# Separate completion semaphores for the attention-output and residual-row loads, and a later point for the second batch of residual rows

A Trainium2 kernel in raw Bass, reviewed for correctness before it was run.

## The reference

~~~python
import numpy as np
import jax
import jax.numpy as jnp
def _softmax(x, axis=-1):
    return jax.nn.softmax(x, axis=axis)
def _gelu(x):
    return jax.nn.gelu(x, approximate=True)
def _silu(x):
    return jax.nn.silu(x)
def _sigmoid(x):
    return jax.nn.sigmoid(x)
def _layernorm(x, axis=-1, eps=1e-05):
    m = jnp.mean(x, axis=axis, keepdims=True)
    v = jnp.var(x, axis=axis, keepdims=True)
    return (x - m) / jnp.sqrt(v + eps)
def _scatter_add(tgt, idx, src, axis=0):
    return tgt.at[idx].add(src)
def _segment_sum(src, seg, n):
    return jax.ops.segment_sum(src, seg, n)
kernel_name = 'mk_seq_postln_d1_jaxref_r4_554610'
def setup_inputs(seed: int=0):
    np.random.seed(seed)
    _w = jnp.asarray
    def _L0_attn_setup():
        import jax, jax.numpy as jnp
        import numpy as np
        NUM_HEADS = 16
        ROPE_BASE = 10000.0
        QK_GAIN_INIT = 12.0
        EPS = 1e-06
        ROPE_MASK = jnp.asarray(np.tile([1.0, 0.0], NUM_HEADS // 2), dtype=jnp.float32)
        def _rope_cos_sin(seqlen, head_dim, dtype):
            half = head_dim // 2
            inv_freq = ROPE_BASE ** (-jnp.arange(0, half, dtype=jnp.float32) / half)
            theta = jnp.arange(seqlen, dtype=jnp.float32)[:, None] * inv_freq[None, :]
            return (jnp.cos(theta).astype(dtype), jnp.sin(theta).astype(dtype))
        def _apply_rope(t, cos, sin):
            d2 = t.shape[-1] // 2
            t1, t2 = (t[..., :d2], t[..., d2:])
            c = cos[None, :, None, :]
            s = sin[None, :, None, :]
            return jnp.concatenate([t1 * c - t2 * s, t1 * s + t2 * c], axis=-1)
        def _unit_norm(t):
            return t * jax.lax.rsqrt(jnp.sum(t * t, axis=-1, keepdims=True) + EPS)
        key = jax.random.key(seed)
        k0, k1, k2 = jax.random.split(key, 3)
        B, S, Dm = (2, 512, 512)
        x = jax.random.normal(k0, (B, S, Dm), dtype=jnp.float32)
        w_qkv = jax.random.normal(k1, (Dm, 3 * Dm), dtype=jnp.float32) * Dm ** (-0.5)
        w_out = jax.random.normal(k2, (Dm, Dm), dtype=jnp.float32) * Dm ** (-0.5)
        q_gain = jnp.full((NUM_HEADS,), QK_GAIN_INIT, dtype=jnp.float32)
        return {'x': x, 'w_qkv': w_qkv, 'w_out': w_out, 'q_gain': q_gain}
    _L0_attn_in = _L0_attn_setup()
    def _L0_ffn_setup():
        import jax, jax.numpy as jnp
        import numpy as np
        B, S, D = (4, 128, 512)
        E, K, H = (8, 2, 352)
        HS = 2 * 352
        ALPHA = 0.001
        W_SCALE = 0.02
        def _moe_forward(hidden_states, gate_w, w_gate, w_up, w_down, sw_gate, sw_up, sw_down):
            b, s, d = hidden_states.shape
            x = hidden_states.reshape(-1, d)
            T = x.shape[0]
            logits = x @ gate_w
            scores = jax.nn.softmax(logits, axis=-1)
            topk_w, topk_idx = jax.lax.top_k(scores, K)
            mask = jax.nn.one_hot(topk_idx, E, dtype=scores.dtype).sum(axis=1)
            ce = mask.mean(axis=0)
            Pi = scores.mean(axis=0)
            aux_loss = (Pi * ce * E).sum() * ALPHA
            comb = jnp.zeros((T, E), dtype=x.dtype)
            comb = comb.at[jnp.arange(T)[:, None], topk_idx].add(topk_w)
            g = jax.nn.silu(jnp.einsum('td,edh->teh', x, w_gate)) * jnp.einsum('td,edh->teh', x, w_up)
            routed = jnp.einsum('teh,ehd,te->td', g, w_down, comb)
            shared = jax.nn.silu(x @ sw_gate) * (x @ sw_up) @ sw_down
            out = (routed + shared).reshape(b, s, d)
            return (out, aux_loss)
        key = jax.random.key(seed)
        ks = jax.random.split(key, 8)
        rn = lambda k, sh: jax.random.normal(k, sh, dtype=jnp.float32)
        return {'hidden_states': rn(ks[0], (B, S, D)), 'gate_w': rn(ks[1], (D, E)) * W_SCALE, 'w_gate': rn(ks[2], (E, D, H)) * W_SCALE, 'w_up': rn(ks[3], (E, D, H)) * W_SCALE, 'w_down': rn(ks[4], (E, H, D)) * W_SCALE, 'sw_gate': rn(ks[5], (D, HS)) * W_SCALE, 'sw_up': rn(ks[6], (D, HS)) * W_SCALE, 'sw_down': rn(ks[7], (HS, D)) * W_SCALE}
    _L0_ffn_in = _L0_ffn_setup()
    _d = {'L0_attn_x': _L0_attn_in['x'], 'L0_attn_w_qkv': _L0_attn_in['w_qkv'], 'L0_attn_w_out': _L0_attn_in['w_out'], 'L0_attn_q_gain': _L0_attn_in['q_gain'], 'L0_ffn_gate_w': _L0_ffn_in['gate_w'], 'L0_ffn_w_gate': _L0_ffn_in['w_gate'], 'L0_ffn_w_up': _L0_ffn_in['w_up'], 'L0_ffn_w_down': _L0_ffn_in['w_down'], 'L0_ffn_sw_gate': _L0_ffn_in['sw_gate'], 'L0_ffn_sw_up': _L0_ffn_in['sw_up'], 'L0_ffn_sw_down': _L0_ffn_in['sw_down']}
    _x0 = _d['L0_attn_x']
    _d['L0_attn_x'] = jax.random.normal(jax.random.fold_in(jax.random.key(seed), 1), (1, 2048, 512), dtype=_x0.dtype)
    del _x0
    return _d
def reference(L0_attn_x, L0_attn_w_qkv, L0_attn_w_out, L0_attn_q_gain, L0_ffn_gate_w, L0_ffn_w_gate, L0_ffn_w_up, L0_ffn_w_down, L0_ffn_sw_gate, L0_ffn_sw_up, L0_ffn_sw_down):
    def _L0_attn_ref(x, w_qkv, w_out, q_gain):
        import jax, jax.numpy as jnp
        import numpy as np
        NUM_HEADS = 16
        ROPE_BASE = 10000.0
        QK_GAIN_INIT = 12.0
        EPS = 1e-06
        ROPE_MASK = jnp.asarray(np.tile([1.0, 0.0], NUM_HEADS // 2), dtype=jnp.float32)
        def _rope_cos_sin(seqlen, head_dim, dtype):
            half = head_dim // 2
            inv_freq = ROPE_BASE ** (-jnp.arange(0, half, dtype=jnp.float32) / half)
            theta = jnp.arange(seqlen, dtype=jnp.float32)[:, None] * inv_freq[None, :]
            return (jnp.cos(theta).astype(dtype), jnp.sin(theta).astype(dtype))
        def _apply_rope(t, cos, sin):
            d2 = t.shape[-1] // 2
            t1, t2 = (t[..., :d2], t[..., d2:])
            c = cos[None, :, None, :]
            s = sin[None, :, None, :]
            return jnp.concatenate([t1 * c - t2 * s, t1 * s + t2 * c], axis=-1)
        def _unit_norm(t):
            return t * jax.lax.rsqrt(jnp.sum(t * t, axis=-1, keepdims=True) + EPS)
        B, S, Dm = x.shape
        H = NUM_HEADS
        D = Dm // H
        qkv = (x @ w_qkv).reshape(B, S, 3, H, D)
        q, k, v = (qkv[:, :, 0], qkv[:, :, 1], qkv[:, :, 2])
        q = _unit_norm(q)
        k = _unit_norm(k)
        cos, sin = _rope_cos_sin(S, D, x.dtype)
        m = ROPE_MASK[None, None, :, None]
        q = m * _apply_rope(q, cos, sin) + (1.0 - m) * q
        k = m * _apply_rope(k, cos, sin) + (1.0 - m) * k
        logits = jnp.einsum('bshd,bthd->bhst', q, k) * q_gain[None, :, None, None]
        causal = jnp.tril(jnp.ones((S, S), dtype=bool))
        logits = jnp.where(causal[None, None], logits, jnp.finfo(logits.dtype).min)
        attn = jax.nn.softmax(logits, axis=-1)
        y = jnp.einsum('bhst,bthd->bshd', attn, v).reshape(B, S, Dm)
        return y @ w_out
    def _L0_ffn_ref(hidden_states, gate_w, w_gate, w_up, w_down, sw_gate, sw_up, sw_down):
        import jax, jax.numpy as jnp
        import numpy as np
        B, S, D = (4, 128, 512)
        E, K, H = (8, 2, 352)
        HS = 2 * 352
        ALPHA = 0.001
        W_SCALE = 0.02
        def _moe_forward(hidden_states, gate_w, w_gate, w_up, w_down, sw_gate, sw_up, sw_down):
            b, s, d = hidden_states.shape
            x = hidden_states.reshape(-1, d)
            T = x.shape[0]
            logits = x @ gate_w
            scores = jax.nn.softmax(logits, axis=-1)
            topk_w, topk_idx = jax.lax.top_k(scores, K)
            mask = jax.nn.one_hot(topk_idx, E, dtype=scores.dtype).sum(axis=1)
            ce = mask.mean(axis=0)
            Pi = scores.mean(axis=0)
            aux_loss = (Pi * ce * E).sum() * ALPHA
            comb = jnp.zeros((T, E), dtype=x.dtype)
            comb = comb.at[jnp.arange(T)[:, None], topk_idx].add(topk_w)
            g = jax.nn.silu(jnp.einsum('td,edh->teh', x, w_gate)) * jnp.einsum('td,edh->teh', x, w_up)
            routed = jnp.einsum('teh,ehd,te->td', g, w_down, comb)
            shared = jax.nn.silu(x @ sw_gate) * (x @ sw_up) @ sw_down
            out = (routed + shared).reshape(b, s, d)
            return (out, aux_loss)
        out, _aux = _moe_forward(hidden_states, gate_w, w_gate, w_up, w_down, sw_gate, sw_up, sw_down)
        return out
    x = L0_attn_x
    x = _layernorm(x + _L0_attn_ref(x, L0_attn_w_qkv, L0_attn_w_out, L0_attn_q_gain), axis=-1)
    x = _layernorm(x + _L0_ffn_ref(x, L0_ffn_gate_w, L0_ffn_w_gate, L0_ffn_w_up, L0_ffn_w_down, L0_ffn_sw_gate, L0_ffn_sw_up, L0_ffn_sw_down), axis=-1)
    return x
_drawn_inputs = setup_inputs
def setup_inputs(seed=0):
    import zlib
    import numpy as np
    out = dict(_drawn_inputs(seed))
    spreads = {'L0_attn_q_gain': (12.0, 0.2)}
    factors = {'L0_ffn_gate_w': 5.569,
     'L0_ffn_w_gate': 4.955,
     'L0_ffn_w_up': 4.85,
     'L0_ffn_w_down': 4.837,
     'L0_ffn_sw_gate': 3.861,
     'L0_ffn_sw_up': 3.774,
     'L0_ffn_sw_down': 3.781}
    for name, (base, spread) in spreads.items():
        noise = np.random.default_rng([zlib.crc32(name.encode()), seed]).standard_normal(out[name].shape)
        drawn = base * np.exp(spread * noise) if base else spread * noise
        out[name] = jnp.asarray(drawn.astype(out[name].dtype))
    for name, factor in factors.items():
        out[name] = (out[name] * factor).astype(out[name].dtype)
    return out
~~~

## The kernel before

This version failed with a data race:

~~~text
RaceCondition: Single-core race (core 0)
WRITE(x_res_89) without proper synchronization with prior op WRITE(y_norm_69) which is DVE instruction #559, but this WRITE is only synchronized with DVE instructions through #555. The current op is SDMA packets on HWDGE queue of SP (qSPDynamicHW) engines 0,1,2,3,4,5,6,7,8,9,10,11,12,13,14,15 (#261 on engine 0).
Prior Instruction I-10751 : DVE TensorTensor wait:S[y_copied]>=16 out=[dt.float32@y_norm_69_set+512:[[1024, 128], [1, 512]]] in=[dt.float32@y_norm_69_set+512:[[1024, 128], [1, 512]], dt.float32@inv_sum_70_set:[[512, 128], [1, 512]]] op=AluOpType.mult  update:S[y_ready]++1
Current Instruction I-644 :  SP DMACopy out=[dt.float32@x_res_89_set+1024:[[2048, 128], [1, 512]]] in=[dt.float32@x_set+393216:[[512, 128], [1, 512]]] queue=qSPDynamicHW mode=Copy oob_is_err=True cce_op=AluOpType.bypass single_packet=False ant_dge_precooked=True  update:S[y_loaded2]+=16
~~~

Parts that the change does not touch are left out, as marked.

~~~python
from contextlib import ExitStack
import numpy as np
import concourse.bass as bass
import concourse.mybir as mybir
F32 = mybir.dt.float32
F32R = mybir.dt.float32r
BF16 = mybir.dt.bfloat16
I32 = mybir.dt.int32
U32 = mybir.dt.uint32
ALU = mybir.AluOpType
ACT = mybir.ActivationFunctionType
AX = mybir.AxisListType.X
P = 128
T, D = 2048, 512
NT, KC = T // P, D // P
HEADS, HD = 16, 32
HG = 4
NG = HEADS // HG
CH = 512
NC, TPC = T // CH, CH // P
E, TOPK, FH, FS = 8, 2, 352, 704
MAX_TILES = TOPK * T // P + E - 1
UNIT_EPS, LN_EPS = 1e-6, 1e-5
MASKED = -1.0e30
RSQRT_GUESS = float(0x5F3759DF)
EXP_SAFE = 80.0
STEP_AT = [0, 4, 12, 24, 40]
SLOTS = STEP_AT[-1]
PROJECT_AT = {(2, 0): 1, (2, 1): 2, (2, 2): 3, (2, 3): 5,
# ... lines 30 to 32 left out
NORMALISE_AT = {(2, 0): 5, (3, 0): 10, (0, 0): 28, (1, 0): 38}
ROTATE_AT = {(2, 0): 6, (3, 0): 13, (0, 0): 29, (1, 0): 39}
TURN_AT = {(2, 0): 8, (2, 1): 13, (3, 0): 16, (3, 1): 23,
           (0, 0): 34, (0, 1): 35, (1, 0): 0, (1, 1): 1}
STACK_AT = {(2, 0): 9, (2, 1): 14, (3, 0): 21, (3, 1): 25,
            (0, 0): 36, (0, 1): 36, (1, 0): 0, (1, 1): 2}
LOAD_W_AT = 21
SPLIT_W_AT = 23
SPLIT_WO_AT = [23, 27, 28, 35, 37]
DIRECT = set(range(STEP_AT[1])) | {4, 5, 10, 11, 12, 13, 22, 24, 36, 37, 38}
DIRECT_LAST = set(range(STEP_AT[1])) | {4, 10, 11, 12, 13, 22, 24, 30, 35, 38}
ADDING = [i for i in range(NC) if any(n not in DIRECT for n in range(STEP_AT[i], STEP_AT[i + 1]))]
FIRST_TURN_AT = (0, 1)
EARLY = 3 * TPC
LATE_X_AT = {2: [12], 3: [13], 6: [14], 7: [15]}
OPENING = [("x", 0), ("x", 1), ("p", 0), ("x", 2), ("x", 3), ("p", 1), ("x", 4), ("x", 5), ("x", 6), ("p", 2),
           ("x", 7), ("p", 3), ("x", 8), ("p", 4), ("x", 9), ("p", 5), ("x", 10), ("p", 6), ("t", 0), ("p", 7),
           ("x", 11), ("t", 1), ("p", 8), ("p", 9), ("p", 10), ("p", 11)]
OPENING_LOW = [("x", 0), ("w", 0), ("x", 1), ("x", 2), ("x", 3), ("shift", 0), ("x", 4), ("x", 5), ("x", 6), ("x", 7),
               ("norm", 0), ("rotate", 0), ("x", 8), ("x", 9), ("t", 0), ("x", 10), ("x", 11), ("t", 1), ("norm", 1), ("rotate", 1)]
FILL_AT = [2, 5, 6, 10, 11, 12, 15, 19, 25, 26, 27, 28, 29]
# ... lines 54 to 71 left out
def build(nc, x, w_qkv, w_out, q_gain, gate_w, w_gate, w_up, w_down, sw_gate, sw_up, sw_down,
          rope_cos, rope_sin, numbers, out):
    with ExitStack() as ctx:
        def sem(name):
            return ctx.enter_context(nc.semaphore(name))
        BASE = -(-nc.sbuf_base // 32) * 32
        TOP = 229344
# ... lines 79 to 120 left out
        scores = ctx.enter_context(nc.psum_tensor("scores", [P, 2, 2, CH], F32))
        bank = [ctx.enter_context(nc.psum_tensor(f"bank{n}", [P, CH], F32)) for n in range(4)]
        y_ps, sums_ps, qkv_ps, turn_ps = bank
        y_dram = nc.dram_tensor("y_scratch", [NG, P, T], F32, kind="Internal").ap()
        turn_dram = nc.dram_tensor("turn_scratch", [NC, 2, 2, P, CH], F32, kind="Internal").ap()
# ... lines 126 to 140 left out
        sums_done, sums_read = sem("sums_done"), sem("sums_read")
        y_copied, y_ready = sem("y_copied"), sem("y_ready")
        y_stored = [sem(f"y_stored{n}") for n in range(2)]
        x1T_h = at("x1T_h", 0, [P, KC, T], F32R)
# ... lines 145 to 158 left out
        GATE, UP, DOWN = 0, 2 * KC * FH, 4 * KC * FH
        SLOT = 4 * KC * FH + 6 * D
# ... lines 161 to 172 left out
        chosen = at("chosen", R0 + 2048, [P, TOPK, NT, E], F32)
        place = at("place", R0 + 3072, [P, NT, E], F32)
        total = at("total", R0 + 3584, [P, NT, E], F32)
        before = at("before", R0 + 4096, [P, 2, NT, E], F32)
        product = at("product", R0 + 5120, [P, NT, E], F32)
        chosen_b = at("chosen_b", R0 + 5632, [P, NT, E], BF16)
        row_max = at("row_max", 205824, [P, NT], F32)
        row_sum = at("row_sum", 205888, [P, NT], F32)
        top_float = at("top_float", 205952, [P, NT, TOPK], F32)
        place_float = at("place_float", 206080, [P, TOPK, NT], F32)
        tiles_int = at("tiles_int", 206208, [P, E], I32)
        tiles_of = at("tiles_of", 206240, [P, E], F32)
        tile_end = at("tile_end", 206272, [P, 2, E], F32)
        tile_start = at("tile_start", 206336, [P, E], F32)
        tile_expert = at("tile_expert", 206368, [P, MAX_TILES], F32)
        weight = at("weight", 206528, [P, TOPK, NT], F32)
        x_tile = at("x_tile", 185344, [P, 2, D], F32)
        xt_h = at("xt_h", 189440, [P, KC, P], F32R)
        xt_l = at("xt_l", 191488, [P, KC, P], F32R)
        silu_t = at("silu_t", 193536, [P, FH], F32)
        hidden = at("hidden", 194944, [P, FH], F32)
        ht_h = at("ht_h", 196352, [P, 3, P], F32R)
        ht_l = at("ht_l", 197888, [P, 3, P], F32R)
        y_tile = at("y_tile", 199424, [P, 2, D], F32)
        extra = at("extra", 133120, [P, 4, TOPK, D], F32)
        stats = at("stats", 207360, [P, TPC, 6], F32)
        moments = at("moments", 207456, [P, TPC, 2], F32)
        var_eps = at("var_eps", 207488, [P, TPC], F32)
        rstd = at("rstd", 207520, [P, TPC], F32)
        mean_over = at("mean_over", 207584, [P, TPC], F32)
        ln_work = at("ln_work", 207552, [P, TPC], F32)
        place_int = at("place_int", 210784, [P, TOPK, NT], I32)
        tile_slot = at("tile_slot", 210912, [P, MAX_TILES], I32)
        tile_needs = at("tile_needs", 211072, [P, MAX_TILES], I32)
        tile_numbers = at("tile_numbers", 211392, [P, MAX_TILES], F32)
        tri_b = at("tri_b", 211584, [P, P], BF16)
        ones_b = at("ones_b", 211840, [P, P], BF16)
        start_int = at("start_int", 212096, [P, E], I32)
        zeros = at("zeros", 212160, [P, P], F32)
        HC = [(0, P), (P, P), (2 * P, FH - 2 * P)]
        xs_dram = nc.dram_tensor("x_sorted", [MAX_TILES * P, D], F32, kind="Internal").ap()
        ys_dram = nc.dram_tensor("y_sorted", [MAX_TILES * P, D], F32, kind="Internal").ap()
        half_dram = nc.dram_tensor("first_half", [T, D], F32, kind="Internal").ap()
        lot0_high, lot0_low, ln_ready = sem("lot0_high"), sem("lot0_low"), sem("ln_ready")
        wo_loaded, wo_high, wo_low = sem("wo_loaded"), sem("wo_high"), sem("wo_low")
        y_loaded = [sem(f"y_loaded{n}") for n in range(4)]
        y_high, y_low = sem("y_high"), sem("y_low")
        projected, res_added, ln_steps, x1_ready = sem("projected"), sem("res_added"), sem("ln_steps"), sem("x1_ready")
        x1_turned, x1T_high, x1T_low = sem("x1_turned"), sem("x1T_high"), sem("x1T_low")
        logits_done, router_steps, router_exp, tables_made = sem("logits_done"), sem("router_steps"), sem("router_exp"), sem("tables_made")
        counted = sem("counted")
        ffn_loaded = [sem(f"ffn_loaded{n}") for n in range(3)]
        ffn_high, ffn_low = sem("ffn_high"), sem("ffn_low")
        gated, silu_done, product_done = sem("gated"), sem("silu_done"), sem("product_done")
        hid_high, hid_low, down_done, down_read = sem("hid_high"), sem("hid_low"), sem("down_done"), sem("down_read")
        half_stored = [sem(f"half_stored{n}") for n in range(2)]
        zero_made, zero_filled = sem("zero_made"), sem("zero_filled")
        scattered = [sem(f"scattered{c}") for c in range(NC)]
        xs_first_loaded = [sem(f"xs_first_loaded{n}") for n in range(2)]
        xs_loaded = [sem(f"xs_loaded{n}") for n in range(2)]
        xs_turned, xt_high, xt_low = sem("xs_turned"), sem("xt_high"), sem("xt_low")
        tile_gated, tile_upped, tile_silu, tile_hidden = sem("tile_gated"), sem("tile_upped"), sem("tile_silu"), sem("tile_hidden")
        hid_turned, ht_high, ht_low = sem("hid_turned"), sem("ht_high"), sem("ht_low")
        tile_done, tile_copied = sem("tile_done"), sem("tile_copied")
        ys_stored = [sem(f"ys_stored{n}") for n in range(2)]
        half_loaded, gathered = sem("half_loaded"), [sem(f"gathered{n}") for n in range(4)]
        extras_added = sem("extras_added")
        numbers_loaded = sem("numbers_loaded")
        out_ready, last_ready, out_stored = sem("out_ready"), sem("last_ready"), sem("out_stored")
        out_rows = out.rearrange("b s d -> (b s) d")
        z_ps = [scores[:, 0, 0], scores[:, 0, 1]]
        x1T_ps = [bank[0][:], bank[1][:]]
        def y_of(t):
            return y_raw[:, t % 4] if t >= TPC else y_first[t][:]
        def x_of(t):
            return x_res[:, t % 4] if t >= TPC else x_first[t][:]
        logits_ps, counts_ps = turn_ps, qkv_ps
        gate_tile, up_tile, xt_ps, ht_ps, out_tile = scores[:, 0, 0], scores[:, 0, 1], scores[:, 1, 0], scores[:, 1, 1], bank[0]
        LOTS = E + 2
        PIECES = 3
        RAW_AT = [0, KC * FH, 2 * KC * FH]
        def slot_of(lot):
            return (lot + 1) % 2
        def weights_of(lot):
            if 0 < lot < LOTS - 1:
                return w_gate[lot - 1], w_up[lot - 1], w_down[lot - 1]
            half = slice(0, FH) if lot == 0 else slice(FH, FS)
            return sw_gate[:, half], sw_up[:, half], sw_down[half, :]
        def areas_of(lot, piece):
            slot, first = slot_of(lot), (GATE, UP, DOWN)[piece]
            n = KC * FH if piece < 2 else 3 * D
            r, full = FH - 2 * P, 2 * D
            if piece < 2:
                cuts = [(P, 0, n)]
            else:
                cuts = [(P, 0, full), (r, full, n)]
            return [(raw[0:p, RAW_AT[piece] + a:RAW_AT[piece] + b],
                     [ffn_w[0:p, slot, first + low * n + a:first + low * n + b] for low in range(2)]) for p, a, b in cuts]
        def stationary(slot, at_, low, k, c0, cn):
            first = at_ + low * KC * FH + k * FH + c0
            return ffn_w[:, slot, first:first + cn]
        def load_y(sp, t):
            sp.dma_start(y_of(t), y_dram[:, :, t * P:(t + 1) * P].rearrange("g p t -> p g t")).then_inc(y_loaded[t % 4], 16)
            sp.dma_start(x_of(t), x_rows[t * P:(t + 1) * P, :]).then_inc(y_loaded[t % 4], 16)
        def load_piece(sp, lot, piece):
            if lot == 1:
                sp.wait_ge(lot0_low, piece + 1)
            if lot > 1:
                sp.wait_ge(ffn_low, PIECES * (lot - 2) + piece + 1)
            src, to = weights_of(lot)[piece], raw[:, RAW_AT[piece]:]
            if piece < 2:
                sp.dma_start(to[:, 0:KC * FH].rearrange("p (k n) -> p k n", k=KC), src.rearrange("(k p) n -> p k n", p=P)).then_inc(ffn_loaded[piece], 16)
            else:
                sp.dma_start(to[:, 0:2 * D].rearrange("p (k n) -> p k n", k=2), src[0:2 * P].rearrange("(k p) n -> p k n", p=P)).then_inc(ffn_loaded[piece], 16)
                sp.dma_start(to[0:FH - 2 * P, 2 * D:3 * D], src[2 * P:FH]).then_inc(ffn_loaded[piece], 16)
        def tail_sync(sp):
            for n in range(2):
                sp.wait_ge(y_stored[n], 16 * NC * NG // 2)
            for t in range(2 * TPC, NT):
                if t == 2 * TPC:
                    sp.wait_ge(sums_done, len(ADDING) * NG)
                    sp.wait_ge(wo_low, NG + 1)
                    for piece in range(PIECES):
                        load_piece(sp, 0, piece)
                sp.wait_ge(y_low, t - 3)
                sp.wait_ge(y_high, t - 3)
                sp.wait_ge(res_added, t - 3)
                load_y(sp, t)
            for piece in range(2):
                load_piece(sp, 1, piece)
            def store_half(t):
                sp.wait_ge(down_read, t + 1)
                sp.dma_start(half_dram[t * P:(t + 1) * P, :], stage[:, t % 2]).then_inc(half_stored[t % 2], 16)
            for t in range(TPC):
                store_half(t)
            sp.wait_ge(router_steps, R_STEPS)
            load_piece(sp, 1, 2)
            for t in range(TPC, 2 * TPC):
                store_half(t)
            for piece in range(2):
                load_piece(sp, 2, piece)
            load_piece(sp, 2, 2)
            for n in range(2):
                sp.wait_ge(half_stored[n], 16 * STASHED // 2)
            for c in range(STASHED // TPC):
                sp.wait_ge(scattered[c], 16 * TOPK * TPC)
                for t in range(TPC * c, TPC * (c + 1)):
                    sp.dma_start(x1[:, t], half_dram[t * P:(t + 1) * P, :]).then_inc(half_loaded, 16)
            for lot in range(3, LOTS):
                for piece in range(PIECES):
                    load_piece(sp, lot, piece)
            for t in range(NT):
                if t < NT - TPC // 2:
                    sp.wait_ge(out_ready, t + 1)
                else:
                    sp.wait_ge(last_ready, t + 1 - (NT - TPC // 2))
                sp.dma_start(out_rows[t * P:(t + 1) * P, :], x1[:, t]).then_inc(out_stored, 16)
            sp.wait_ge(out_stored, 16 * NT)
        def tail_tensor(pe):
            pe.wait_ge(wo_high, NG + 1)
            pe.wait_ge(wo_low, NG + 1)
            for t in range(NT):
                pe.wait_ge(y_high, t + 1)
                pe.wait_ge(y_low, t + 1)
                if t >= 2:
                    pe.wait_ge(res_added, t - 1)
                for m, (ys, ws) in enumerate(((y_h, wo_h), (y_l, wo_h), (y_h, wo_l))):
                    for g in range(NG):
                        mm = nc.tensor.matmul(z_ps[t % 2], ys[:, t % 2, g, :], ws[:, g, :],
                                              start=(m == 0 and g == 0), stop=(m == 2 and g == NG - 1))
                mm.then_inc(projected, 1)
                if t >= TURN_LAG:
                    pe_turn_x1(pe, t - TURN_LAG)
                if t > TURN_LAG:
                    pe_logits(pe, t - TURN_LAG - 1)
# ... lines 348 to 456 left out
                            pe.wait_ge(product_done, n - 1)
                        for which, at_ in enumerate((GATE, UP)):
                            for m, (xs, low) in enumerate(((x1T_h, 0), (x1T_l, 0), (x1T_h, 1))):
                                for k in range(KC):
                                    mm = nc.tensor.matmul(scores[0:hn, which, n % 2, :], stationary(slot, at_, low, k, h0, hn),
                                                          xs[:, k, c * CH:(c + 1) * CH],
                                                          start=(m == 0 and k == 0), stop=(m == 2 and k == KC - 1))
                            mm.then_inc(gated, 1)
                            if half == 1 and c == 0 and hc == 0 and which == 0:
                                pe_tile_down(pe, MAX_TILES)
                        if half == 0 and n == 0:
                            for s in range(NT - TURN_LAG, NT - TPC):
                                pe_logits(pe, s)
                        if half == 0 and n < 2:
                            for s in range(NT - TPC + 2 * n, NT - TPC + 2 * n + 2):
                                pe_turn_x1(pe, s)
                        if half == 0 and 1 <= n < 3:
                            for s in range(NT - TPC + 2 * n - 2, NT - TPC + 2 * n):
                                pe_logits(pe, s)
                    if half == 0 and c == NC and hc == 0:
                        turn_x_tile(pe, 0, 0, 0)
                    if half == 1 and hc == 0 and c == 1:
                        pe.wait_ge(tile_copied, MAX_TILES)
                    if hc == 0 and c:
                        b -= 1
                        pe.wait_ge(hid_high, 3 * (b + 1))
                        pe.wait_ge(hid_low, 3 * (b + 1))
                        for tt in range(TPC):
                            n = 4 * b + tt
                            if n >= 2:
                                pe.wait_ge(down_read, n - 1)
                            for m, (hs, low) in enumerate(((hid_h, 0), (hid_l, 0), (hid_h, 1))):
                                for k, (k0, kn) in enumerate(HC):
                                    first = DOWN + (low * 3 + k) * D
                                    mm = nc.tensor.matmul(bank[n % 2][:], hs[0:kn, k, tt * P:(tt + 1) * P], ffn_w[0:kn, slot, first:first + D],
                                                          start=(m == 0 and k == 0), stop=(m == 2 and k == 2))
                            mm.then_inc(down_done, 1)
                            if half == 0 and n == COUNT_AFTER:
                                pe_count(pe)
        def pe_count(pe):
            pe.wait_ge(router_steps, CHOSEN_STEPS)
            pe.wait_ge(tables_made, 1)
            flat = chosen_b[:].rearrange("p t e -> p (t e)")
            nc.tensor.matmul(counts_ps[:, 0:NT * E], tri_b[:], flat, start=True, stop=True)
            nc.tensor.matmul(counts_ps[:, NT * E:2 * NT * E], ones_b[:], flat, start=True, stop=True).then_inc(counted, 1)
        def act_split_y(act, t):
            act.wait_ge(y_loaded[t % 4], 32 * (t // 4 + 1))
            if t == 0:
                act.wait_ge(scores_ready, 2 * SLOTS * NG)
            if t >= 2:
                act.wait_ge(projected, t - 1)
            nc.scalar.copy(y_h[:, t % 2], y_of(t)).then_inc(y_high, 1)
        def tail_scalar(act):
            for t in range(NT + 2):
                if t + 1 < NT:
                    act_split_y(act, t + 1)
                if t % 4 == 1 and 4 < t < NT:
                    act_norm(act, t // 4 - 1, lambda i: rows[:, i], x1_ready)
                if t in LOT0_HIGH_AT:
                    piece = LOT0_HIGH_AT.index(t)
                    act.wait_ge(ffn_loaded[piece], 16 if piece < 2 else 32)
                    if piece == 0:
                        act.wait_ge(pv_done, SLOTS * NG)
                    for src, (high, low) in areas_of(0, piece):
                        last = nc.scalar.copy(high, src)
                    last.then_inc(lot0_high, 1)
                if t >= TURN_LAG:
                    act_x1T(act, t - TURN_LAG)
            act_shared(act, 0)
            act_split_x(act, 0, 0)
            each_tile(act, act_tile)
            act_shared(act, 1)
            act_norm(act, NC - 1, lambda i: x1[:, TPC * (NC - 1) + i], out_ready, TPC // 2)
        def act_split_x(act, i, odd):
            act.wait_ge(xs_turned, i + 1)
            if not isinstance(i, int) or i:
                act.wait_ge(tile_upped, i)
            else:
                act.wait_ge(down_done, NT)
            nc.scalar.copy(xt_h[:], xt_ps.rearrange("p (k n) -> p k n", k=KC)).then_inc(xt_high, 1)
            if not isinstance(i, int) or i + 2 < MAX_TILES:
                act.dma_start(x_tile[:, odd], xs_dram[bass.ds((i + 2) * P, P), :]).then_inc(xs_loaded[odd], 16)
        def act_tile(act, j, half, odd):
            if is_tile(j):
                act.wait_ge(tile_gated, j + 1)
                if has_last(j):
                    act.wait_ge(tile_hidden, j)
                nc.scalar.activation(silu_t[:], gate_tile[:, 0:FH], ACT.Silu).then_inc(tile_silu, 1)
            if has_last(j):
                act.wait_ge(hid_turned, j)
                if not isinstance(j, int) or j > 1:
                    act.wait_ge(tile_done, j)
                nc.scalar.copy(ht_h[:, 0:2], ht_ps[:, 0:2 * P].rearrange("p (k n) -> p k n", k=2))
# ... lines 550 to 583 left out
                    act.wait_ge(product_done, n + 1)
                    if b:
                        act.wait_ge(down_done, 4 * b)
                    nc.scalar.copy(hid_h[0:hn, hc], silu[0:hn, n % 2]).then_inc(hid_high, 1)
                    if half == 0 and n == 0:
                        act_norm(act, NC - 1, lambda i: rows[:, i], x1_ready)
                    if half == 0 and n < 2:
                        for s in range(NT - TPC + 2 * n, NT - TPC + 2 * n + 2):
                            act_x1T(act, s)
                    if half == 1 and 3 * c + hc in APPLY_AT:
                        ready = APPLY_AT.index(3 * c + hc)
                        act_norm(act, ready, lambda i: x1[:, TPC * ready + i], out_ready)
                    if half == 0 and n == ROUTER_AT[0]:
                        act.wait_ge(router_steps, 4)
                        nc.scalar.activation(shares[:], shares[:], ACT.Exp).then_inc(router_exp, 1)
        def layernorm(n, c):
            for i in range(TPC):
                nc.vector.bn_aggr(moments[:, i], stats[:, i]).then_inc(ln_steps, 1)
            nc.vector.wait_ge(ln_steps, n + 4)
            nc.vector.tensor_scalar(var_eps[:], moments[:, :, 1], LN_EPS, None, ALU.add).then_inc(ln_steps, 1)
            nc.vector.wait_ge(ln_steps, n + 5)
            if c:
                nc.vector.wait_ge(x1_ready, min(TPC * c, NT))
            if c > NC:
                nc.vector.wait_ge(out_ready, TPC * (c - NC))
            dve_rsqrt(rstd[:], ln_work[:], var_eps[:], ln_steps, n + 5)
            nc.vector.scalar_tensor_tensor(mean_over[:], moments[:, :, 0], -1.0, rstd[:], ALU.mult, ALU.mult).then_inc(ln_ready, 1)
        LN_STEPS = 4 + 4 + 1 + 11
        CHOSEN_STEPS = 10
        TURN_LAG = 6
        STASHED = 2 * TPC
        EXTRAS_AT = [(), (), (), (3,), (4, 5), (), (9, 10), (), (11, 12, 13), (), (), ()]
        EXTRAS_AFTER = [(0, 1, 2), (6, 7, 8), (14, 15), ()]
        STATS_AT = [5, 7, 9]
        NORM_AT = [5, 7, 10]
        APPLY_AT = [6, 8, 11]
        LOT0_HIGH_AT = [9, 11, 13]
        LOT0_LOW_AT = [9, 11, 13]
        def tail_vector(dve):
            for t in range(NT + 2):
                if t < NT:
                    dve.wait_ge(projected, t + 1)
                    if t >= 4:
                        dve.wait_ge(x1_ready, t - 3)
                    if t % 4 == 0 and t:
                        dve.wait_ge(ln_ready, t // 4)
                    nc.vector.tensor_tensor(rows[:, t % 4], z_ps[t % 2], x_of(t), ALU.add).then_inc(res_added, 1)
                    dve.wait_ge(res_added, t + 1)
                    nc.vector.bn_stats(stats[:, t % TPC], rows[:, t % 4]).then_inc(ln_steps, 1)
                if t >= TURN_LAG:
                    dve_x1T(dve, t - TURN_LAG)
                if t < NT and t % TPC == TPC - 1:
                    c = t // TPC
                    dve.wait_ge(ln_steps, LN_STEPS * c + 4)
                    layernorm(LN_STEPS * c + 4, c)
                if t in LOT0_LOW_AT:
                    piece = LOT0_LOW_AT.index(t)
                    dve.wait_ge(lot0_high, piece + 1)
                    for src, (high, low) in areas_of(0, piece):
                        last = nc.vector.tensor_tensor(low, src, high.bitcast(F32), ALU.subtract)
                    last.then_inc(lot0_low, 1)
            dve_shared(dve, 0)
            dve_split_x(dve, 0)
            each_tile(dve, dve_tile)
            dve_shared(dve, 1)
            dve_stats(dve, NC - 1)
            final_norm(dve, NC - 1)
            dve.wait_ge(ln_ready, 2 * NC)
            for i in range(TPC // 2, TPC):
                t = NT - TPC + i
                nc.vector.tensor_scalar(x1[:, t], x1[:, t], moments[:, i, 0:1], rstd[:, i:i + 1],
                                        ALU.subtract, ALU.mult).then_inc(last_ready, 1)
        def dve_split_x(dve, i):
            dve.wait_ge(xt_high, i + 1)
            nc.vector.tensor_tensor(xt_l[:], xt_ps.rearrange("p (k n) -> p k n", k=KC), xt_h[:].bitcast(F32),
                                    ALU.subtract).then_inc(xt_low, 1)
        def dve_tile(dve, j, half, odd):
            if has_last(j):
                dve.wait_ge(ht_high, j)
                nc.vector.tensor_tensor(ht_l[:, 0:2], ht_ps[:, 0:2 * P].rearrange("p (k n) -> p k n", k=2),
                                        ht_h[:, 0:2].bitcast(F32), ALU.subtract)
                nc.vector.tensor_tensor(ht_l[0:FH - 2 * P, 2], ht_ps[0:FH - 2 * P, 2 * P:3 * P],
                                        ht_h[0:FH - 2 * P, 2].bitcast(F32), ALU.subtract).then_inc(ht_low, 1)
            if is_tile(j):
                dve.wait_ge(tile_silu, j + 1)
                dve.wait_ge(tile_upped, j + 1)
                if has_last(j):
                    dve.wait_ge(hid_turned, j)
                nc.vector.tensor_tensor(hidden[:], silu_t[:], up_tile[:, 0:FH], ALU.mult).then_inc(tile_hidden, 1)
            if has_next(j):
                dve_split_x(dve, j + 1)
        def final_norm(dve, c):
            n = LN_STEPS * (NC + c) + 4
# ... lines 677 to 742 left out
        ROUTER_AT = [2, 2, 3, 5]
        COUNT_AFTER = 1
        PLACE_STEPS = 38
        R_STEPS = 54
# ... lines 747 to 848 left out
        def tail_gpsimd(pool):
# ... lines 850 to 881 left out
            for t in range(NT):
                if t >= 4:
                    pool.wait_ge(extras_added, TOPK * (t - 3))
                for k in range(TOPK):
                    nc.gpsimd.indirect_dma_start(out=extra[:, t % 4, k], out_offset=None, in_=ys_dram,
                                                 in_offset=bass.IndirectOffsetOnAxis(ap=place_int[:, k, t:t + 1], axis=0)).then_inc(gathered[t % 4], 16)
        x_rows = x.rearrange("b s d -> (b s) d")
        block = ctx.enter_context(nc.Block())
        def later(g):
# ... lines 891 to 912 left out
        def _(sp):
            sp.dma_start(x_early[:, 0], x_rows[0:P, :]).then_inc(x_loaded[0], 16)
            load_w(sp, 0)
            for t in range(1, NT):
                sp.dma_start(x_tile_in(t), x_rows[t * P:(t + 1) * P, :]).then_inc(x_loaded[t], 16)
            for to, of in ((cos, rope_cos), (sin, rope_sin)):
                sp.dma_start(to[:].rearrange("p c t f -> p (c t) f"), of.rearrange("(t p) f -> p t f", p=P)).then_inc(tables_loaded, 16)
# ... lines 920 to 929 left out
                sp.wait_ge(turn_high, n + 1)
                sp.dma_start(turn_dram[c, which, 0], turned_h[:, which].bitcast(F32)).then_inc(turn_stored[which], 16)
                sp.wait_ge(turn_low, n + 1)
                sp.dma_start(turn_dram[c, which, 1], turned_l[:, which].bitcast(F32)).then_inc(turn_stored[which], 16)
            def stack(g, c, which):
                C = NC * g + c
                stacked, to = ((q_stacked, q_stack[:, c % 2]), (k_stacked, k_stack[:, :, c * CH:(c + 1) * CH]))[which]
                parts = ((0, 0, 1), (0, 1, 0))[which]
                if C:
                    sp.wait_ge(stacked, 48 * C)
                if which and g:
                    sp.wait_ge(scores_ready, 2 * (SLOTS * (g - 1) + STEP_AT[3] + TPC * (c + 1)))
                if not which and (g or c >= 2):
                    there = g if c >= 2 else g - 1
                    sp.wait_ge(scores_ready, 2 * (SLOTS * there + STEP_AT[(c - 2) % 4 + 1]))
                sp.wait_ge(turn_stored[which], 32 * (C + 1))
                for s, part in enumerate(parts):
                    sp.dma_start(to[s * HD:(s + 1) * HD].bitcast(F32),
                                 turn_dram[c, which, part].rearrange("(h d) n -> d h n", d=HD)).then_inc(stacked, 16)
            def store_y(g, i):
                step = NC * g + i
                sp.wait_ge(y_ready, step + 1)
                sp.dma_start(y_dram[g, :, i * CH:(i + 1) * CH], y_norm[:, i % 2, :]).then_inc(y_stored[i % 2], 16)
            def group(g):
                for slot in range(SLOTS):
                    for gg, c, which in work_at(TURN_AT, slot, g):
                        store_turned(gg, c, which)
                    for gg, c, which in work_at(STACK_AT, slot, g):
                        stack(gg, c, which)
                    if slot in STEP_AT and slot:
                        store_y(g, STEP_AT.index(slot) - 1)
                    if g < NG - 1 and slot in FILL_AT:
                        sp.wait_ge(scores_ready, 2 * (SLOTS * g + slot))
                        fill_zeros(len(FILL_AT) * g + FILL_AT.index(slot))
                    if slot == LOAD_W_AT:
                        sp.wait_ge(turned, 2 * (NC * g + 3))
                        sp.wait_ge(q_roped, 2 * (NC * g + 4))
                        sp.wait_ge(k_roped, 2 * (NC * g + 4))
                        if has_following(g):
                            load_w(sp, g + 1)
                        else:
                            sp.dma_start(wo_raw[:], w_out.rearrange("(g p) n -> p g n", p=P)).then_inc(wo_loaded, 16)
                            sp.dma_start(gw_raw[:], gate_w.rearrange("(k p) n -> p k n", p=P)).then_inc(wo_loaded, 16)
                            sp.wait_ge(y_stored[0], 16 * (NC * g + 2) // 2)
                            for t in range(TPC):
                                load_y(sp, t)
                if not has_following(g):
                    sp.wait_ge(pv_done, SLOTS * NG)
                    sp.wait_ge(y_stored[0], 16 * (NC * g + 2) // 2)
                    sp.wait_ge(y_stored[1], 16 * (NC * g + 2) // 2)
                    for t in range(TPC, 2 * TPC):
                        load_y(sp, t)
                store_y(g, NC - 1)
            for which in range(2):
                store_turned(0, 0, which)
                stack(0, 0, which)
            for g in range(NG):
                group(g)
            tail_sync(sp)
        def pe_project(g, c, tt):
            n = 4 * (NC * g + c) + tt
            if tt == 0 and c == 0:
                nc.tensor.wait_ge(w_high, g + 1)
            if later(g) or c or tt:
                nc.tensor.wait_ge(qkv_copied, n)
            if not later(g):
                nc.tensor.wait_ge(xT_high, TPC * c + tt + 1)
                nc.tensor.wait_ge(xT_low, TPC * c + tt + 1)
            tok = slice((TPC * c + tt) * P, (TPC * c + tt + 1) * P)
            for m, (xs, ws) in enumerate(((xT_h, wqkv_h), (xT_l, wqkv_h), (xT_h, wqkv_l))):
                if tt == 0 and c == 0 and m == 2:
                    nc.tensor.wait_ge(w_low, g + 1)
                for k in range(KC):
                    mm = nc.tensor.matmul(qkv_ps[:, 0:3 * P], xs[:, k, tok], ws[:, k, :],
                                          start=(m == 0 and k == 0), stop=(m == 2 and k == KC - 1))
            mm.then_inc(qkv_done, 1)
        def pe_turn_x(t):
            nc.tensor.wait_ge(x_loaded[t], 16)
            if t == EARLY:
                nc.tensor.wait_ge(turn_low, 4)
            elif t > EARLY:
                nc.tensor.wait_ge(xT_low, t)
            elif t >= 4:
                nc.tensor.wait_ge(xT_low, t - 3)
            for k in range(KC):
                mm = nc.tensor.transpose(xT_bank(t)[:, k * P:(k + 1) * P], x_tile_in(t)[:, k * P:(k + 1) * P], ident[:])
            mm.then_inc(x_turned, 1)
        def pe_turn(g, c, which):
            C = NC * g + c
            if not later(g) and c == 2:
                nc.tensor.wait_ge(xT_low, NT)
            if which == 0:
                nc.tensor.wait_ge(q_roped, 2 * (C + 1))
# ... lines 1023 to 1110 left out
        def act_copy_qkv(g, c, tt):
            C = NC * g + c
# ... lines 1113 to 1128 left out
        def act_turn_high(g, c, which):
            C = NC * g + c
# ... lines 1131 to 1215 left out
        def dve_norms(g, c):
            C = NC * g + c
# ... lines 1218 to 1228 left out
        def dve_rotate(g, c):
            C = NC * g + c
# ... lines 1231 to 1269 left out
        def dve_outputs(g, i):
            step = NC * g + i
            nc.vector.wait_ge(pv_done, SLOTS * g + STEP_AT[i + 1])
            if later(g) or i:
                nc.vector.wait_ge(y_ready, step)
            nc.vector.transpose(inv_sum[:], sums_ps[:]).then_inc(sums_read, 1)
            nc.vector.wait_ge(sums_read, step + 1)
# ... lines 1277 to 1280 left out
            nc.vector.wait_ge(y_copied, step + 1)
            nc.vector.tensor_tensor(y_norm[:, i % 2, :], y_norm[:, i % 2, :], inv_sum[:], ALU.mult).then_inc(y_ready, 1)
        def dve_shift(dve):
            dve.wait_ge(tables_loaded, 16 * (3))
# ... lines 1285 to 1383 left out
def kernel(L0_attn_x, L0_attn_w_qkv, L0_attn_w_out, L0_attn_q_gain, L0_ffn_gate_w, L0_ffn_w_gate, L0_ffn_w_up,
# ... lines 1385 to 1396 left out
    args = [nc.dram_tensor(name, a.shape, mybir.dt.from_np(a.dtype), kind="ExternalInput").ap()
            for name, a in arrays.items()]
    out = nc.dram_tensor("out", L0_attn_x.shape, F32, kind="ExternalOutput").ap()
# ... lines 1400 to 1403 left out
~~~

## The change

The tail prefetches attention output and residual input rows while the last head group is still finishing. The residual buffer `x_res` shares SBUF with the `y_norm` staging tile, so the residual rows of tiles 4 to 7 now load only after every `y_norm` store has landed. The y loads of those tiles stay early. Residual rows get their own semaphores, `x_row_loaded`, so the ScalarE split of y need not wait for them and VectorE waits just before its residual add.

~~~diff
--- before.py
+++ after.py
@@ -215,8 +215,9 @@
         half_dram = nc.dram_tensor("first_half", [T, D], F32, kind="Internal").ap()
         lot0_high, lot0_low, ln_ready = sem("lot0_high"), sem("lot0_low"), sem("ln_ready")
         wo_loaded, wo_high, wo_low = sem("wo_loaded"), sem("wo_high"), sem("wo_low")
         y_loaded = [sem(f"y_loaded{n}") for n in range(4)]
+        x_row_loaded = [sem(f"x_row_loaded{n}") for n in range(4)]
         y_high, y_low = sem("y_high"), sem("y_low")
         projected, res_added, ln_steps, x1_ready = sem("projected"), sem("res_added"), sem("ln_steps"), sem("x1_ready")
         x1_turned, x1T_high, x1T_low = sem("x1_turned"), sem("x1T_high"), sem("x1T_low")
         logits_done, router_steps, router_exp, tables_made = sem("logits_done"), sem("router_steps"), sem("router_exp"), sem("tables_made")
@@ -272,9 +273,10 @@
             first = at_ + low * KC * FH + k * FH + c0
             return ffn_w[:, slot, first:first + cn]
         def load_y(sp, t):
             sp.dma_start(y_of(t), y_dram[:, :, t * P:(t + 1) * P].rearrange("g p t -> p g t")).then_inc(y_loaded[t % 4], 16)
-            sp.dma_start(x_of(t), x_rows[t * P:(t + 1) * P, :]).then_inc(y_loaded[t % 4], 16)
+        def load_x_row(sp, t):
+            sp.dma_start(x_of(t), x_rows[t * P:(t + 1) * P, :]).then_inc(x_row_loaded[t % 4], 16)
         def load_piece(sp, lot, piece):
             if lot == 1:
                 sp.wait_ge(lot0_low, piece + 1)
             if lot > 1:
@@ -287,8 +289,11 @@
                 sp.dma_start(to[0:FH - 2 * P, 2 * D:3 * D], src[2 * P:FH]).then_inc(ffn_loaded[piece], 16)
         def tail_sync(sp):
             for n in range(2):
                 sp.wait_ge(y_stored[n], 16 * NC * NG // 2)
+            sp.wait_ge(y_ready, NC * NG)
+            for t in range(TPC, 2 * TPC):
+                load_x_row(sp, t)
             for t in range(2 * TPC, NT):
                 if t == 2 * TPC:
                     sp.wait_ge(sums_done, len(ADDING) * NG)
                     sp.wait_ge(wo_low, NG + 1)
@@ -297,8 +302,9 @@
                 sp.wait_ge(y_low, t - 3)
                 sp.wait_ge(y_high, t - 3)
                 sp.wait_ge(res_added, t - 3)
                 load_y(sp, t)
+                load_x_row(sp, t)
             for piece in range(2):
                 load_piece(sp, 1, piece)
             def store_half(t):
                 sp.wait_ge(down_read, t + 1)
@@ -499,9 +505,9 @@
             flat = chosen_b[:].rearrange("p t e -> p (t e)")
             nc.tensor.matmul(counts_ps[:, 0:NT * E], tri_b[:], flat, start=True, stop=True)
             nc.tensor.matmul(counts_ps[:, NT * E:2 * NT * E], ones_b[:], flat, start=True, stop=True).then_inc(counted, 1)
         def act_split_y(act, t):
-            act.wait_ge(y_loaded[t % 4], 32 * (t // 4 + 1))
+            act.wait_ge(y_loaded[t % 4], 16 * (t // 4 + 1))
             if t == 0:
                 act.wait_ge(scores_ready, 2 * SLOTS * NG)
             if t >= 2:
                 act.wait_ge(projected, t - 1)
@@ -626,8 +632,9 @@
                     if t >= 4:
                         dve.wait_ge(x1_ready, t - 3)
                     if t % 4 == 0 and t:
                         dve.wait_ge(ln_ready, t // 4)
+                    dve.wait_ge(x_row_loaded[t % 4], 16 * (t // 4 + 1))
                     nc.vector.tensor_tensor(rows[:, t % 4], z_ps[t % 2], x_of(t), ALU.add).then_inc(res_added, 1)
                     dve.wait_ge(res_added, t + 1)
                     nc.vector.bn_stats(stats[:, t % TPC], rows[:, t % 4]).then_inc(ln_steps, 1)
                 if t >= TURN_LAG:
@@ -972,8 +979,9 @@
                             sp.dma_start(gw_raw[:], gate_w.rearrange("(k p) n -> p k n", p=P)).then_inc(wo_loaded, 16)
                             sp.wait_ge(y_stored[0], 16 * (NC * g + 2) // 2)
                             for t in range(TPC):
                                 load_y(sp, t)
+                                load_x_row(sp, t)
                 if not has_following(g):
                     sp.wait_ge(pv_done, SLOTS * NG)
                     sp.wait_ge(y_stored[0], 16 * (NC * g + 2) // 2)
                     sp.wait_ge(y_stored[1], 16 * (NC * g + 2) // 2)
~~~

## The check

The check is the build for the chip, then a run in the instruction-level simulator with its race detector on. The run must end, and the outputs must be finite and agree with the reference within bounds. The ways it can end:

A. it passes
B. a data race: two accesses to the same memory (SBUF, PSUM or DRAM) that nothing orders, a PSUM bank conflict among them
C. a semaphore race: a wait that different increments can meet, or an increment or clear that is not ordered with a wait and can change what the wait sees
D. deadlock or hang: instructions wait on each other for ever, whether the build finds the cycle, the simulator stops, or the run times out
E. NaN or inf turns up in an output or on the way
F. wrong values: finite, but they differ from the reference by more than the check allows
G. a read of memory that was never written or still holds another tile's data, or an access out of bounds
H. the build refuses the kernel: no space, an operand or instruction that the hardware rules do not allow, or a check of the builder such as low-precision accumulation
I. the chip stops the program with an error

## The review, before the run

**`x_res` over `y_norm`, the reported race.** The failing write was `x_res` slot 2 (t=6) against the step-15 multiply into `y_norm` slot 1. The x load of t=5, issued earlier, was not flagged. With 2048-byte slots this puts all of `y_norm` inside `x_res` slots 1 to 3.

SP now issues x rows 4 to 7 after `sp.wait_ge(y_stored[n], 16 * NC * NG // 2)`, which is 128 = 8 stores × 16 on each semaphore. That covers the DMA reads of steps 14 and 15. `sp.wait_ge(y_ready, NC * NG)` is 16, the increment of the step-15 multiply itself. It covers that write and, in VectorE order, the last reads and writes of `inv_sum`. Closed.

**y loads still early.** `load_y` for t=4..7 runs before the last `store_y`. It reads tokens 512..1023, stored in steps 1, 5, 9 and 13. Step 13 is the seventh store on `y_stored[1]`, so 16*(12+2)//2 = 112 is exact. Tiles 0..3 need step 12, the seventh on `y_stored[0]`, also 112.

The destinations `y_raw` slots 0 to 2 were issued in the failing run without a report. Slot 3 (t=7) came after the failure and its address is not shown. A guard before it is `sp.wait_ge(pv_done, SLOTS * NG)`.

**`y_loaded` counts.** There is one DMA per tile, at t = n, n+4, n+8, n+12. The wait is `16 * (t // 4 + 1)`: 16, 32, 48, 64. These match. The low half of y is made in code not shown. It has to follow `y_high`, which carries ScalarE's wait; a leftover 32-based wait there would hang.

**`x_row_loaded` counts.** Tiles 0..3 are loaded at slot 21, 4..7 at the head of `tail_sync`, and 8..15 in its loop. Each tile is loaded exactly once. VectorE waits `16 * (t // 4 + 1)` right before reading `x_of(t)`. The add no longer depends on the chain through ScalarE.

**Two loads on one semaphore.** Load t=4 is not ordered after the consumer's wait for t=0, so the increments could mix. For x rows, SP waits for the step-15 store between the two loads. That store is later on the same queue and uses the same 16 engines.

For y, a turned tile is stored at slot 23 and awaited by `sp.wait_ge(turn_stored[which], 32 * (C + 1))` at slot 25, between the two batches. The Trainium skill's DMA page says an engine's semaphore write lands after all its earlier writes. So the first 16 counts belong to the first load. From t=8 on, `y_low`, `y_high` and `res_added` at t-3 order each load after its consumer.

**Buffer reuse.** `x_res[t % 4]` for t≥8 follows `sp.wait_ge(res_added, t - 3)`, the add of row t-4. `y_raw` follows both split semaphores. Both are safe.

**Lost ordering.** ScalarE and TensorE no longer learn through the `y_loaded` wait that the x load is done. The only shown reader of `x_of(t)` is the VectorE add, and later reuse passes through `res_added`.

**Deadlock.** The delayed x rows need the step-15 store, then `y_ready` 16, then VectorE's output step, then `pv_done` 160. None of these needs an x row. Row 8 needs `res_added` ≥ 5, which needs row 4, loaded before the loop. ScalarE reaches its first `act_norm` at t=5 with only y tiles up to 6. No cycle found.

**PSUM.** Bank use is unchanged. `z_ps` and the transpose banks keep their existing gates.

**Numerics, shapes, resources.** The same bytes reach the same buffers, and the added resource is four semaphores. The visible declarations leave room.

**Least trusted.** The early `y_raw` load of t=7, and tail buffers whose addresses are not shown. Tail work on tiles 0..7 may start before the last VectorE output step, so a tail buffer outside `x_res` laid over `inv_sum` could race. If `inv_sum` directly follows `y_norm`, it may fall in `x_res` slot 3, which is now covered.

Chances: A 0.63, B 0.17, C 0.05, D 0.05, E 0.01, F 0.05, G 0.02, H 0.01, I 0.01.

Forecast: A

## The result

The version passed the check.

## Why

**The reported race.** The earlier run decides the central point. Its SP copy reads `x` from element 393216, which is row 768, so it is the residual row of t=6 going to `x_res` slot 2. The prior write is a multiply into the second half of `y_norm`.

SP had last waited in `store_y` for step 14, `y_ready` ≥ 15. That does not cover #559, the step-15 multiply.

In the old code the x rows of t=4..7 stood before `store_y(g, NC - 1)`. Now only `load_y` stays there, and the rows are issued at the head of `tail_sync`. By then SP has passed `sp.wait_ge(y_ready, step + 1)` with step 15. It has also passed `sp.wait_ge(y_stored[n], 16 * NC * NG // 2)`, 128 on each semaphore, so all eight stores on each have finished reading `y_norm`.

The added `sp.wait_ge(y_ready, NC * NG)` asks again for 16, which `store_y` already obtained on the same engine. By the code it adds no ordering. A build without it was not run.

**The split semaphores.** Each `y_loaded[n]` now receives four increments of 16, for t = n, n+4, n+8 and n+12. ScalarE waits `16 * (t // 4 + 1)`: 16, 32, 48, 64.

Had the factor 32 stayed, t=4 would wait for 64. Only the loads of t=0 and t=4, 32 in all, come before SP's loop. There t=8 waits for `y_high` ≥ 5, which only the split of t=4 gives. That would be a deadlock (not run).

**The residual add.** Formerly `projected` carried the x load to VectorE through ScalarE's wait on both copies. That path now covers y only. `dve.wait_ge(x_row_loaded[t % 4], 16 * (t // 4 + 1))` replaces it, directly before `x_of(t)` is read. Without it nothing in the code shown orders that read after its load, which would be a data race (not run).

**Place in SP's order.** Rows 4 to 7 are loaded before the loop from t=8. At t=8 SP waits for `res_added` ≥ 5, which needs row 4. Had these loads been put after the loop, SP would wait for an add that itself waits for a later SP load (not run).

**Reuse.** For t≥8, `sp.wait_ge(res_added, t - 3)` protects `x_res`. The waits on `y_low` and `y_high` at t-3 protect `y_raw`.

**Early y loads.** Tiles 4 to 7 read tokens written in steps 1, 5, 9 and 13. Step 13 is the seventh store on `y_stored[1]`, so the wait for 112 is exact.

**What is not settled.** The addresses of `x_res`, `y_norm`, `y_raw` and `inv_sum` are not shown. The pass says the simulator found no conflict among them, not how far apart they lie.

The failing report has `y_norm` slot 1 overlapping `x_res` slot 2. For any offset that fits this, the load of t=5 also touched `y_norm`, whose step-14 store had not been awaited. No report names that pair. Both are DMAs on SP's queue, which the detector may count as ordered, so the silence about that pair does not show that the bytes were apart.

## On a chip

The loads of t and t+4 share a completion semaphore, and for the first two batches SP does not wait for the consumer between them. The Trainium skill's "DMA: Bandwidth & Descriptors" page warns that increments of two DMAs in flight can mix in one count; the safety here rests on that page's strongly ordered semaphore writes and on later stores of the same queue that SP does await. No chip run is shown.

## The review in hindsight

The forecast was right. The deciding step was to count the new position of the x loads against both uses of `y_norm`: 128 on each `y_stored` for the DMA reads, and 16 on `y_ready` for the last multiply. The counts for both split semaphores and the deadlock check over row 4 and row 8 also hold.

One credit is misplaced. The review says of the added `y_ready` wait that "It covers that write". SP had already waited for the same value in `store_y` for step 15. The move past that store, not the new wait, closes the race.

One inference rests on an unstated assumption: "The x load of t=5, issued earlier, was not flagged", from which it places all of `y_norm` in slots 1 to 3. It follows if the detector would have reported t=5 against the step-15 multiply, whichever ran first. At that very placement t=5 overlaps `y_norm` slot 0, and the step-14 store that reads it had not been awaited, since the old wait was for 112. That pair went unreported too, but it is two DMAs on SP's queue, which the detector may count as ordered, so it does not refute the inference about the multiply. The forecast did not hang on this, because all four rows were moved.

The place given least trust, the early `y_raw` load of t=7 and tail buffers over `inv_sum`, raised no report in the passing run.

## What to carry to other kernels

When a prefetch goes into memory that overlaps a staging buffer, place it after the staging buffer's last write and after completion of the DMAs that read it, and count both on the issuing engine. When one completion semaphore is split in two, recompute every wait on the old one and give its own wait to each consumer that no longer learns of its load through another engine's wait, because an ordering that used to arrive through another engine may be gone. Check also that a delayed load still stands, in its issuing engine's code order, before any wait that depends on it.
